# A change to a kernel

A Trainium2 kernel in Tile for eight cores. Each change is traced through the code before it is run; then its result is given, and at the end why.

## The inputs

From the reference program:

~~~python
kernel_name = 'mk_adj_resnorm_d1_adj_r2_68ea5c'
_drawn_inputs = setup_float32
def setup_float32(seed: int=0):
    np.random.seed(seed)
    _w = jnp.asarray
    def _rec_inputs():
        import jax
        import jax.numpy as jnp
        _gk = jax.random.key(0)
        x = -0.0005207 + 1.001 * jax.random.normal(jax.random.fold_in(_gk, 1), (4096, 128), jnp.float32)
        _a = jax.random.bernoulli(jax.random.fold_in(_gk, 2), 0.000976562, (4096, 4096))
        _a = jnp.logical_or(_a, jnp.eye(4096, dtype=bool))
        _af = _a.astype(jnp.float32)
        adj = _af
        return (x, adj)
    x, adj = _rec_inputs()
    def _L0_gnn_setup():
        import jax, jax.numpy as jnp
        import numpy as np
        N = 4096
        D_IN = 128
        D_OUT = 128
        key = jax.random.key(0)
        k_x, k_a, k_w, k_bias = jax.random.split(key, 4)
        x = jax.random.normal(k_x, (N, D_IN), dtype=jnp.float32)
        A_shape = jax.random.randint(k_a, (N, N), 0, 2).astype(jnp.float32)
        A_shape = A_shape.at[jnp.arange(N), jnp.arange(N)].set(1.0)
        lim = 1.0 / np.sqrt(D_IN)
        W = jax.random.uniform(k_w, (D_OUT, D_IN), jnp.float32, -lim, lim)
        bias = jax.random.uniform(k_bias, (D_OUT,), jnp.float32, -lim, lim)
        b = jnp.ones((1,), dtype=jnp.float32)
        return {'x': x, 'A_shape': A_shape, 'W': W, 'bias': bias, 'b': b}
    _L0_gnn_all = _L0_gnn_setup()
    _L0_gnn_in = {k: v for k, v in _L0_gnn_all.items() if k in ('W', 'bias', 'b')}
    del _L0_gnn_all
    return {'x': x, 'adj': adj, 'L0_gnn_W': _L0_gnn_in['W'], 'L0_gnn_bias': _L0_gnn_in['bias'], 'L0_gnn_b': _L0_gnn_in['b']}
def setup_float32(seed=0):
    import zlib
    import numpy as np
    out = dict(_drawn_inputs(seed))
    spreads = {}
    factors = {}
    for name, (base, spread) in spreads.items():
        noise = np.random.default_rng([zlib.crc32(name.encode()), seed]).standard_normal(out[name].shape)
        drawn = base * np.exp(spread * noise) if base else spread * noise
        out[name] = jnp.asarray(drawn.astype(out[name].dtype))
    for name, factor in factors.items():
        out[name] = (out[name] * factor).astype(out[name].dtype)
    return out
def setup_inputs():
    return {k: jnp.asarray(v).astype(jnp.bfloat16) for k, v in setup_float32(0).items()}
~~~

## The kernel

This version passes the check below.

~~~python
from concourse import bass, mybir
import concourse.masks as masks
from concourse.libnrt import PhysicalAddress, get_dma_mask_from_physical, logical_to_physical_core_id
F32 = mybir.dt.float32
I32 = mybir.dt.int32
BF = mybir.dt.bfloat16
ACT = mybir.ActivationFunctionType
ALU = mybir.AluOpType
AX = mybir.AxisListType
N, D, P, B = 4096, 128, 128, 512
DW = D + 2
POOL, SP = mybir.EngineType.Pool, mybir.EngineType.SP
def input_shard_spec():
    return {}
def _route(arm, rank):
    base = arm.logical - arm.logical % 8
    pa = PhysicalAddress.from_phys(logical_to_physical_core_id(base + rank, arm.node_id_4), node_id=arm.node_id_4)
    return pa
def _mask(src, dst):
    return get_dma_mask_from_physical(src.phys, dst.phys)
def kernel(tc, ins, outs):
    nc = tc.nc
    x, adj, W, bias, b = ins["x"], ins["adj"], ins["L0_gnn_W"], ins["L0_gnn_bias"], ins["L0_gnn_b"]
    out = outs[0]
    pid = nc.sync.partition_id()
    off = [nc.sync.snap(((pid + k) % 8) * B) for k in range(5)]
    with (
        tc.sbuf_pool(name="const", bufs=1) as cp,
        tc.sbuf_pool(name="work", bufs=3) as wp,
        tc.psum_pool(name="ps_s", bufs=1) as ps_s,
        tc.psum_pool(name="ps_a", bufs=2) as ps_a,
        tc.psum_pool(name="ps_e", bufs=1) as ps_e,
        tc.psum_pool(name="ps_o", bufs=1) as ps_o,
    ):
        bb = cp.tile([P, 1], BF, name="bb")
        nc.scalar.dma_start(out=bb[:], in_=b[:].partition_broadcast(P))
        xN = cp.tile([P, 4, D], BF, name="xN")
        nc.sync.dma_start(out=xN[:], in_=x[bass.ds(off[0], B), :].rearrange("(t p) d -> p t d", p=P))
        xq, aIJ, aJI = {}, {}, {}
        for k in range(5):
            xq[k] = cp.tile([P, 4, D], BF, name=f"xq{k}")
            aIJ[k] = cp.tile([P, 4, B], BF, name=f"aij{k}")
            if 1 <= k <= 3:
                aJI[k] = cp.tile([P, 4, B], BF, name=f"aji{k}")
        def load_x(k):
            nc.sync.dma_start(out=xq[k][:], in_=x[bass.ds(off[k], B), :].rearrange("(p t) d -> p t d", t=4))
        def load_ij(k):
            nc.sync.dma_start(
                out=aIJ[k][:],
                in_=adj[bass.ds(off[0], B), bass.ds(off[k], B)].rearrange("(t p) j -> p t j", p=P))
        def load_ji(k):
            nc.sync.dma_start(
                out=aJI[k][:],
                in_=adj[bass.ds(off[k], B), bass.ds(off[0], B)].rearrange("(p t) j -> p t j", t=4))
        load_x(1)
        load_ij(1)
        load_x(2)
        load_ji(1)
        load_x(3)
        load_ij(2)
        load_ji(2)
        load_x(4)
        load_x(0)
        load_ij(3)
        load_ji(3)
        load_ij(4)
        load_ij(0)
        wt = cp.tile([P, D], BF, name="wt")
        nc.scalar.dma_start(out=wt[:], in_=W[:, :])
        bias_b = cp.tile([P, D], BF, name="bias_b")
        nc.scalar.dma_start(out=bias_b[:], in_=bias[:].partition_broadcast(P))
        idf = cp.tile([P, P], F32, name="idf")
        masks.make_identity(nc, idf[:])
        idb = cp.tile([P, P], BF, name="idb")
        nc.vector.tensor_copy(out=idb[:], in_=idf[:])
        bs = cp.tile([P, 1], F32, name="bs")
        nc.vector.tensor_scalar(out=bs[:], in0=bb[:], scalar1=0.125, scalar2=None, op0=ALU.mult)
        nc.scalar.preload_act_table(ACT.Sqrt)
        ss = cp.tile([P, 8], F32, name="ss")
        nrm = cp.tile([P, 8], F32, name="nrm")
        rn0 = cp.tile([P, 8], F32, name="rn0")
        sqN = cp.tile([P, 4, D], BF, name="sqN")
        junk = cp.tile([P, D], BF, name="junk")
        nc.vector.tensor_tensor(out=sqN[:], in0=xN[:], in1=xN[:], op=ALU.mult)
        nc.vector.reduce_sum(out=ss[:, 0:4], in_=sqN[:], axis=AX.X)
        for t in range(4):
            nc.scalar.activation(out=junk[:], in_=xq[1][:, t], func=ACT.Square, accum_out=ss[:, 4 + t:5 + t])
        nc.scalar.activation(out=nrm[:], in_=ss[:], func=ACT.Sqrt)
        nc.scalar.preload_act_table(ACT.Exp)
        nc.vector.reciprocal(out=rn0[:], in_=nrm[:])
        xnN = cp.tile([P, 4, D], BF, name="xnN")
        xnq, xnT, x1 = {}, {}, {}
        for k in range(5):
            xnq[k] = cp.tile([P, 4, D], BF, name=f"xnq{k}")
            xnT[k] = cp.tile([P, 4, P], BF, name=f"xnT{k}")
            x1[k] = cp.tile([P, 4, DW], BF, name=f"x1_{k}")
        ownT = cp.tile([P, 4, P], BF, name="ownT")
        x1N = cp.tile([P, 4, DW], BF, name="x1N")
        for t in range(4):
            nc.vector.tensor_scalar(out=xnN[:, t], in0=xN[:, t], scalar1=rn0[:, t:t + 1], scalar2=bs[:, 0:1],
                                    op0=ALU.mult, op1=ALU.mult)
        for t in range(4):
            nc.vector.tensor_scalar(out=xnq[1][:, t], in0=xq[1][:, t], scalar1=rn0[:, 4 + t:5 + t], scalar2=None,
                                    op0=ALU.mult)
        def transpose4(dst, src, copy):
            pt = ps_a.tile([P, 4, P], BF, name="at")
            for q in range(4):
                nc.tensor.transpose(out=pt[:, q], in_=src[:, q], identity=idb[:])
            copy(out=dst[:], in_=pt[:])
        transpose4(ownT, xnN, nc.vector.tensor_copy)
        transpose4(xnT[1], xnq[1], nc.scalar.copy)
        def ones_aug(dst, src):
            nc.gpsimd.memset(dst[:, :, D:DW], 1.0)
            nc.gpsimd.tensor_copy(out=dst[:, :, 0:D], in_=src[:])
        ones_aug(x1[1], xq[1])
        ones_aug(x1N, xN)
        def rsqrt(dst, v, n):
            h = cp.tile([P, n], I32, name=f"nwh{dst.tensor.name}")
            t1 = cp.tile([P, n], F32, name=f"nwt{dst.tensor.name}")
            t2 = cp.tile([P, n], F32, name=f"nwu{dst.tensor.name}")
            nc.vector.tensor_scalar(out=h[:], in0=v.bitcast(I32), scalar1=1, scalar2=None,
                                    op0=ALU.logical_shift_right)
            nc.vector.tensor_scalar(out=dst.bitcast(I32), in0=h[:], scalar1=-1.0, scalar2=float(0x5F3759DF),
                                    op0=ALU.mult, op1=ALU.add)
            for _ in range(3):
                nc.vector.tensor_tensor(out=t1[:], in0=dst, in1=dst, op=ALU.mult)
                nc.vector.scalar_tensor_tensor(out=t2[:], in0=t1[:], scalar=-0.5, in1=v, op0=ALU.mult, op1=ALU.mult)
                nc.vector.scalar_tensor_tensor(out=dst, in0=t2[:], scalar=1.5, in1=dst, op0=ALU.add, op1=ALU.mult)
        def prep(k):
            sq = wp.tile([P, 4, D], BF, name="sq")
            sk = cp.tile([P, 4], F32, name=f"sk{k}")
            rk = cp.tile([P, 4], F32, name=f"rk{k}")
            nc.gpsimd.tensor_tensor(out=sq[:], in0=xq[k][:], in1=xq[k][:], op=ALU.mult)
            nc.vector.reduce_sum(out=sk[:], in_=sq[:], axis=AX.X)
            rsqrt(rk[:], sk[:], 4)
            nc.gpsimd.tensor_tensor(out=xnq[k][:], in0=xq[k][:],
                                    in1=rk[:].unsqueeze(2).to_broadcast([P, 4, D]), op=ALU.mult)
            transpose4(xnT[k], xnq[k], nc.vector.tensor_copy)
            ones_aug(x1[k], xq[k])
        acc = [ps_o.tile([P, 2, DW], F32, name=f"acc{a}") for a in range(2)]
        send = {k: cp.tile([P, 4, DW], BF, name=f"send{k}") for k in (1, 2, 3)}
        recv = {k: cp.tile([P, 4, DW], BF, name=f"recv{k}") for k in (1, 2, 3)}
        first = [True, True]
        def accumulate(it, lhsT, rhs):
            a = it // 2
            nc.tensor.matmul(out=acc[a][:, it % 2], lhsT=lhsT, rhs=rhs, start=first[a], stop=True,
                             skip_group_check=True)
            first[a] = False
        def step(k, half):
            s = ps_s.tile([P, 2, B], F32, name="s")
            for h in range(2):
                nc.tensor.matmul(out=s[:, h], lhsT=xnT[k][:, 2 * half + h],
                                 rhs=ownT[:].rearrange("p t q -> p (t q)"), start=True, stop=True)
            tt = wp.tile([P, 2, B], F32, name="tt")
            nc.scalar.activation(out=tt[:], in_=s[:], func=ACT.Tanh)
            g = wp.tile([P, 2, B], BF, name="g")
            nc.scalar.activation(out=g[:], in_=tt[:], func=ACT.Exp, scale=8.0)
            at = ps_a.tile([P, 2, 4, P], BF, name="at")
            for h in range(2):
                jt = 2 * half + h
                for it in range(4):
                    nc.tensor.transpose(out=at[:, h, it], in_=aIJ[k][:, it].rearrange("p (q t) -> p t q", t=4)[:, jt],
                                        identity=idb[:])
            e1 = wp.tile([P, 2, B], BF, name="e1")
            nc.vector.tensor_tensor(out=e1[:], in0=g[:], in1=at[:].rearrange("p h t q -> p h (t q)"), op=ALU.mult)
            for h in range(2):
                ev = e1[:, h].rearrange("p (q t) -> p t q", t=4)
                for it in range(4):
                    accumulate(it, ev[:, it], x1[k][:, 2 * half + h])
            if k in send:
                e2 = wp.tile([P, 2, B], BF, name="e2")
                nc.vector.tensor_tensor(out=e2[:], in0=g[:], in1=aJI[k][:, 2 * half:2 * half + 2], op=ALU.mult)
                et = ps_e.tile([P, 2, 4, P], BF, name="et")
                for h in range(2):
                    for it in range(4):
                        nc.tensor.transpose(out=et[:, h, it], in_=e2[:, h, it * P:(it + 1) * P], identity=idb[:])
                ets = wp.tile([P, 2, 4, P], BF, name="ets")
                nc.vector.tensor_copy(out=ets[:].rearrange("p h t q -> p (h t q)").bitcast(F32),
                                      in_=et[:].rearrange("p h t q -> p (h t q)").bitcast(F32))
                oj = ps_e.tile([P, 2, DW], F32, name="oj")
                for h in range(2):
                    for it in range(4):
                        nc.tensor.matmul(out=oj[:, h], lhsT=ets[:, h, it], rhs=x1N[:, it],
                                         start=(h == 0 and it == 0), stop=True, skip_group_check=True)
                nc.vector.tensor_copy(out=send[k][:, 2 * half:2 * half + 2], in_=oj[:])
        every = cp.tile([P, 8, 4 * D], BF, name="every")
        mine = cp.tile([P, 4, D], BF, name="mine")
        outv = out.rearrange("(r p t) d -> p r (t d)", r=8, t=4)
        cc_cm = tc.collective(replica_groups=[list(range(8))],
                              shared_outs=[recv[1][:], recv[2][:], recv[3][:], every[:]], sems=4)
        with cc_cm as cc:
            def exchange(k):
                for arm in tc.SwitchCoreId([POOL], n=128):
                    r = arm.logical % 8
                    dst = _route(arm, (r + k) % 8)
                    src = _route(arm, (r - k) % 8)
                    cc.remote_dma(recv[k][:], send[k][:], remote_sem=cc.sems[k - 1], pid=dst.pnc,
                                  routing_id=dst.rid, dma_engine_mask=_mask(arm.pa, dst))
                    cc.wait_inc(cc.sems[k - 1], _mask(src, arm.pa).bit_count(), acquire=[recv[k][:]])
            step(1, 0)
            prep(2)
            step(1, 1)
            exchange(1)
            step(2, 0)
            prep(3)
            step(2, 1)
            exchange(2)
            prep(4)
            step(3, 0)
            step(3, 1)
            exchange(3)
            prep(0)
            step(4, 0)
            step(4, 1)
            step(0, 0)
            step(0, 1)
            for k in (1, 2, 3):
                for it in range(4):
                    accumulate(it, idb[:], recv[k][:, it])
            wp_ = ps_a.tile([P, P], BF, name="at")
            nc.tensor.transpose(out=wp_[:], in_=wt[:], identity=idb[:])
            wT = cp.tile([P, D], BF, name="wT")
            nc.vector.tensor_copy(out=wT[:], in_=wp_[:])
            r0 = cp.tile([P, 4, D], F32, name="r0")
            for it in range(4):
                nc.gpsimd.tensor_tensor(out=r0[:, it], in0=xq[0][:, it], in1=bias_b[:], op=ALU.add)
            rs = cp.tile([P, 4], F32, name="rs")
            u = cp.tile([P, 4, D], BF, name="u")
            nc.vector.tensor_copy(out=u[:, 0:2], in_=acc[0][:, :, 0:D])
            nc.scalar.copy(out=u[:, 2:4], in_=acc[1][:, :, 0:D])
            for a in range(2):
                nc.vector.reciprocal(out=rs[:, 2 * a:2 * a + 2], in_=acc[a][:, :, D])
            up = ps_a.tile([P, 4, P], BF, name="at")
            for it in range(4):
                nc.tensor.transpose(out=up[:, it], in_=u[:, it], identity=idb[:])
            uT = cp.tile([P, 4, P], BF, name="uT")
            nc.vector.tensor_copy(out=uT[:], in_=up[:])
            y = ps_a.tile([P, 4, D], F32, name="at")
            for it in range(4):
                nc.tensor.matmul(out=y[:, it], lhsT=uT[:, it], rhs=wT[:], start=(it == 0), stop=True,
                                 skip_group_check=True)
            r = cp.tile([P, 4, D], F32, name="r")
            st = cp.tile([P, 4, 6], F32, name="st")
            mv = cp.tile([P, 4, 2], F32, name="mv")
            for it in range(4):
                nc.vector.scalar_tensor_tensor(out=r[:, it], in0=y[:, it], scalar=rs[:, it:it + 1], in1=r0[:, it],
                                               op0=ALU.mult, op1=ALU.add)
                nc.vector.bn_stats(out=st[:, it], in_=r[:, it])
                nc.vector.bn_aggr(out=mv[:, it], in_=st[:, it])
            ve = cp.tile([P, 4], F32, name="ve")
            rstd = cp.tile([P, 4], F32, name="rstd")
            nc.vector.tensor_scalar(out=ve[:], in0=mv[:, :, 1], scalar1=1e-5, scalar2=None, op0=ALU.add)
            rsqrt(rstd[:], ve[:], 4)
            for it in range(4):
                nc.vector.tensor_scalar(out=mine[:, it], in0=r[:, it], scalar1=mv[:, it, 0:1],
                                        scalar2=rstd[:, it:it + 1], op0=ALU.subtract, op1=ALU.mult)
            for arm in tc.SwitchCoreId([POOL, SP], n=128):
                rk = arm.logical % 8
                if rk:
                    dst = _route(arm, 0)
                    cc.remote_dma(every[:, rk], mine[:].rearrange("p t d -> p (t d)"), remote_sem=cc.sems[3],
                                  pid=dst.pnc, routing_id=dst.rid, dma_engine_mask=_mask(arm.pa, dst))
                else:
                    tot = sum(_mask(_route(arm, s), arm.pa).bit_count() for s in range(1, 8))
                    cc.wait_inc(cc.sems[3], tot, acquire=[every[:]])
                    nc.sync.dma_start(out=outv[:, 0], in_=mine[:].rearrange("p t d -> p (t d)"))
                    nc.sync.dma_start(out=outv[:, 1:8], in_=every[:, 1:8])
~~~

## The check

Each version is built for the chip and then run in the instruction-level simulator with its race detector on. The run must end, and the outputs must be finite and agree with the reference within bounds. A version can fail by a data race, a semaphore race, a deadlock, NaN or inf, wrong values, a read of memory that it has not written, or a refusal by the build. The simulator fills memory that was never written with NaN and refuses most reads of bytes that still belong to an earlier tile. Tile gives a tile its slot at its first write; tiles of one tag take their slots in the order in which the code first writes them, while other ready work may be reordered; a deadlock over slots is found when the kernel is built. The race detector takes semaphore waits and drains, with what follows from them, as order. Queue order serves between TensorE's matmuls and transposes, except in the row-tile case below; on another engine it does not order a compute instruction's write after an earlier compute instruction's read, whatever the distance. It also counts as data races, when nothing orders them, two engines on one PSUM bank and 32-partition quadrant, reads included; two matmuls from different row tiles of one tiling mode into one bank and quadrant; and two Pool instructions in which different Q7 cores both read or both write the same 16 partitions, the cores being counted from each operand's start partition. A wait on an engine's compute instruction covers its earlier compute instructions. Most reads of SBUF or PSUM bytes last written under another tensor's name are refused, padding included.

## Change 1, to the kernel above

~~~diff
--- before.py
+++ after.py
@@ -18,6 +18,14 @@
     return pa
 def _mask(src, dst):
     return get_dma_mask_from_physical(src.phys, dst.phys)
+ORDER = """
+S0 at0 th0 xt2 at1 xe2 ex0 S1 th1 e2_0 e1_0 ex1 et0 S2 es0 at2 th2 e2_1 oj0 e1_1 xt3 ex2 S3 oc0 xe3 et1 th3 e1_2
+av0 e2_2 at3 ex3 S4 es1 at4 th4 e2_3 et2 e1_3 oj1 ex4 es2 S5 oc1 X1 av1 th5 e1_4 et3 e2_4 oj2 ex5 es3 S6 oc2 at5 th6
+et4 e1_5 xt4 ex6 S7 es4 oj3 xe4 th7 e2_6 at6 oc3 X2 av2 ex7 e1_6 S8 et6 th8 oj4 es6 av4 ex8 oc4 S9 av3 th9 at7 oj6
+ex9 e1_7 av5 oc6 X3 W1 ra1 at8 at9 e1_8 av6 W2 ra2 e1_9 av7 av8 W3 ra3 av9
+""".split()
+STEPS = [(1, 0), (1, 1), (2, 0), (2, 1), (3, 0), (0, 0), (3, 1), (0, 1), (4, 0), (4, 1)]
+LAST = {1: 1, 2: 3, 3: 6}
 def kernel(tc, ins, outs):
     nc = tc.nc
     x, adj, W, bias, b = ins["x"], ins["adj"], ins["L0_gnn_W"], ins["L0_gnn_bias"], ins["L0_gnn_b"]
@@ -26,24 +34,32 @@
     off = [nc.sync.snap(((pid + k) % 8) * B) for k in range(5)]
     with (
         tc.sbuf_pool(name="const", bufs=1) as cp,
-        tc.sbuf_pool(name="work", bufs=3) as wp,
+        tc.sbuf_pool(name="work", bufs=4) as wp,
         tc.psum_pool(name="ps_s", bufs=1) as ps_s,
         tc.psum_pool(name="ps_a", bufs=2) as ps_a,
         tc.psum_pool(name="ps_e", bufs=1) as ps_e,
         tc.psum_pool(name="ps_o", bufs=1) as ps_o,
+        tc.manual_schedule(engines={mybir.EngineType.PE, mybir.EngineType.Activation, mybir.EngineType.DVE,
+                                    mybir.EngineType.Pool, mybir.EngineType.SP}),
     ):
         bb = cp.tile([P, 1], BF, name="bb")
-        nc.scalar.dma_start(out=bb[:], in_=b[:].partition_broadcast(P))
-        xN = cp.tile([P, 4, D], BF, name="xN")
-        nc.sync.dma_start(out=xN[:], in_=x[bass.ds(off[0], B), :].rearrange("(t p) d -> p t d", p=P))
-        xq, aIJ, aJI = {}, {}, {}
-        for k in range(5):
-            xq[k] = cp.tile([P, 4, D], BF, name=f"xq{k}")
-            aIJ[k] = cp.tile([P, 4, B], BF, name=f"aij{k}")
-            if 1 <= k <= 3:
-                aJI[k] = cp.tile([P, 4, B], BF, name=f"aji{k}")
-        def load_x(k):
-            nc.sync.dma_start(out=xq[k][:], in_=x[bass.ds(off[k], B), :].rearrange("(p t) d -> p t d", t=4))
+        wt = cp.tile([P, D], BF, name="wt")
+        bias_r = cp.tile([1, D], BF, name="bias_r")
+        ones_r = cp.tile([1, P], BF, name="ones_r")
+        xN = cp.tile([P, 4, DW], BF, name="xN")
+        xI = cp.tile([P, 4, D], BF, name="xI")
+        xq = {k: cp.tile([P, 4, D], BF, name=f"xq{k}") for k in (1, 2)}
+        x1 = {k: cp.tile([P, 4, DW], BF, name=f"x1_{k}") for k in (1, 2, 3, 4)}
+        x1[0] = xN
+        aIJ = {k: cp.tile([P, 4, B], BF, name=f"aij{k}") for k in range(5)}
+        aJI = {k: cp.tile([P, 4, B], BF, name=f"aji{k}") for k in (1, 2, 3)}
+        eps = cp.tile([P, 1], F32, name="eps")
+        warm = cp.tile([P, B], BF, name="warm")
+        idf = cp.tile([P, P], F32, name="idf")
+        idb = cp.tile([P, P], BF, name="idb")
+        bs = cp.tile([P, 1], F32, name="bs")
+        def rows(k):
+            return x[bass.ds(off[k], B), :].rearrange("(p t) d -> p t d", t=4)
         def load_ij(k):
             nc.sync.dma_start(
                 out=aIJ[k][:],
@@ -52,91 +68,105 @@
             nc.sync.dma_start(
                 out=aJI[k][:],
                 in_=adj[bass.ds(off[k], B), bass.ds(off[0], B)].rearrange("(p t) j -> p t j", t=4))
-        load_x(1)
+        nc.scalar.preload_act_table(ACT.Sqrt)
+        nc.scalar.dma_start(out=bb[:], in_=b[:].partition_broadcast(P))
+        nc.gpsimd.memset(warm[:], 0.0)
+        nc.gpsimd.memset(xN[:, :, D:DW], 1.0)
+        for k in (1, 2, 3, 4):
+            nc.gpsimd.memset(x1[k][:, :, D:DW], 1.0)
+        nc.gpsimd.memset(eps[:], 1e-5)
+        nc.gpsimd.memset(ones_r[:], 1.0)
+        nc.sync.dma_start(out=xN[:, :, 0:D], in_=x[bass.ds(off[0], B), :].rearrange("(t p) d -> p t d", p=P))
+        nc.sync.dma_start(out=xq[1][:], in_=rows(1))
+        nc.sync.dma_start(out=xq[2][:], in_=rows(2))
         load_ij(1)
-        load_x(2)
         load_ji(1)
-        load_x(3)
+        nc.sync.dma_start(out=x1[1][:, :, 0:D], in_=rows(1))
+        nc.sync.dma_start(out=x1[3][:, :, 0:D], in_=rows(3))
         load_ij(2)
         load_ji(2)
-        load_x(4)
-        load_x(0)
+        nc.sync.dma_start(out=x1[2][:, :, 0:D], in_=rows(2))
+        nc.sync.dma_start(out=x1[4][:, :, 0:D], in_=rows(4))
         load_ij(3)
         load_ji(3)
+        load_ij(0)
         load_ij(4)
-        load_ij(0)
-        wt = cp.tile([P, D], BF, name="wt")
-        nc.scalar.dma_start(out=wt[:], in_=W[:, :])
-        bias_b = cp.tile([P, D], BF, name="bias_b")
-        nc.scalar.dma_start(out=bias_b[:], in_=bias[:].partition_broadcast(P))
-        idf = cp.tile([P, P], F32, name="idf")
+        nc.sync.dma_start(out=xI[:], in_=rows(0))
+        nc.sync.dma_start(out=wt[:], in_=W[:, :])
+        nc.sync.dma_start(out=bias_r[:], in_=bias[:].rearrange("(o d) -> o d", o=1))
         masks.make_identity(nc, idf[:])
-        idb = cp.tile([P, P], BF, name="idb")
+        wps = ps_e.tile([P, B], F32, name="oj")
+        for _ in range(9):
+            nc.tensor.matmul(out=wps[:], lhsT=warm[:, 0:P], rhs=warm[:], start=True, stop=True)
         nc.vector.tensor_copy(out=idb[:], in_=idf[:])
-        bs = cp.tile([P, 1], F32, name="bs")
         nc.vector.tensor_scalar(out=bs[:], in0=bb[:], scalar1=0.125, scalar2=None, op0=ALU.mult)
-        nc.scalar.preload_act_table(ACT.Sqrt)
-        ss = cp.tile([P, 8], F32, name="ss")
-        nrm = cp.tile([P, 8], F32, name="nrm")
-        rn0 = cp.tile([P, 8], F32, name="rn0")
-        sqN = cp.tile([P, 4, D], BF, name="sqN")
+        ss = cp.tile([P, 12], F32, name="ss")
+        nrm = cp.tile([P, 12], F32, name="nrm")
+        rn = cp.tile([P, 12], F32, name="rn")
         junk = cp.tile([P, D], BF, name="junk")
-        nc.vector.tensor_tensor(out=sqN[:], in0=xN[:], in1=xN[:], op=ALU.mult)
-        nc.vector.reduce_sum(out=ss[:, 0:4], in_=sqN[:], axis=AX.X)
+        junk2 = cp.tile([P, D], BF, name="junk2")
+        xnN = cp.tile([P, 4, D], BF, name="xnN")
+        xnq = {k: cp.tile([P, 4, D], BF, name=f"xnq{k}") for k in (2, 3, 4)}
+        xnT = {k: cp.tile([P, 4, P], BF, name=f"xnT{k}") for k in range(5)}
+        ownT = cp.tile([P, 4, P], BF, name="ownT")
+        def sq(src, c, eng):
+            for t in ((0, 1) if eng == "a" else (2, 3)):
+                if eng == "a":
+                    nc.scalar.activation(out=junk[:], in_=src[:, t, 0:D], func=ACT.Square,
+                                         accum_out=ss[:, c + t:c + t + 1])
+                else:
+                    nc.vector.scalar_tensor_tensor(out=junk2[:], in0=src[:, t, 0:D], scalar=1.0, in1=src[:, t, 0:D],
+                                                   op0=ALU.mult, op1=ALU.mult, accum_out=ss[:, c + t:c + t + 1])
+        sq(xN, 0, "a")
+        sq(xN, 0, "v")
+        nc.scalar.activation(out=nrm[:, 0:4], in_=ss[:, 0:4], func=ACT.Sqrt)
+        sq(xq[1], 4, "a")
+        sq(xq[1], 4, "v")
+        pt1 = ps_a.tile([P, 4, P], BF, name="at")
         for t in range(4):
-            nc.scalar.activation(out=junk[:], in_=xq[1][:, t], func=ACT.Square, accum_out=ss[:, 4 + t:5 + t])
-        nc.scalar.activation(out=nrm[:], in_=ss[:], func=ACT.Sqrt)
-        nc.scalar.preload_act_table(ACT.Exp)
-        nc.vector.reciprocal(out=rn0[:], in_=nrm[:])
-        xnN = cp.tile([P, 4, D], BF, name="xnN")
-        xnq, xnT, x1 = {}, {}, {}
-        for k in range(5):
-            xnq[k] = cp.tile([P, 4, D], BF, name=f"xnq{k}")
-            xnT[k] = cp.tile([P, 4, P], BF, name=f"xnT{k}")
-            x1[k] = cp.tile([P, 4, DW], BF, name=f"x1_{k}")
-        ownT = cp.tile([P, 4, P], BF, name="ownT")
-        x1N = cp.tile([P, 4, DW], BF, name="x1N")
+            nc.tensor.transpose(out=pt1[:, t], in_=xq[1][:, t], identity=idb[:])
+        sq(xq[2], 8, "a")
+        nc.vector.reciprocal(out=rn[:, 0:4], in_=nrm[:, 0:4])
+        pt0 = ps_a.tile([P, 4, P], BF, name="at")
         for t in range(4):
-            nc.vector.tensor_scalar(out=xnN[:, t], in0=xN[:, t], scalar1=rn0[:, t:t + 1], scalar2=bs[:, 0:1],
-                                    op0=ALU.mult, op1=ALU.mult)
+            nc.vector.tensor_scalar(out=xnN[:, t], in0=xN[:, t, 0:D], scalar1=rn[:, t:t + 1], scalar2=None,
+                                    op0=ALU.mult)
+            nc.tensor.transpose(out=pt0[:, t], in_=xnN[:, t], identity=idb[:])
+        nc.vector.tensor_scalar(out=ownT[:], in0=pt0[:], scalar1=bs[:, 0:1], scalar2=None, op0=ALU.mult)
+        sq(xq[2], 8, "v")
+        nc.scalar.activation(out=nrm[:, 4:12], in_=ss[:, 4:12], func=ACT.Sqrt)
+        nc.scalar.preload_act_table_set("exp_and_others")
+        nc.vector.tensor_copy(out=xnT[1][:], in_=pt1[:])
+        nc.vector.reciprocal(out=rn[:, 4:12], in_=nrm[:, 4:12])
+        nc.vector.tensor_copy(out=xnT[0][:], in_=pt0[:])
         for t in range(4):
-            nc.vector.tensor_scalar(out=xnq[1][:, t], in0=xq[1][:, t], scalar1=rn0[:, 4 + t:5 + t], scalar2=None,
+            nc.vector.tensor_scalar(out=xnq[2][:, t], in0=xq[2][:, t], scalar1=rn[:, 8 + t:9 + t], scalar2=None,
                                     op0=ALU.mult)
-        def transpose4(dst, src, copy):
-            pt = ps_a.tile([P, 4, P], BF, name="at")
-            for q in range(4):
-                nc.tensor.transpose(out=pt[:, q], in_=src[:, q], identity=idb[:])
-            copy(out=dst[:], in_=pt[:])
-        transpose4(ownT, xnN, nc.vector.tensor_copy)
-        transpose4(xnT[1], xnq[1], nc.scalar.copy)
-        def ones_aug(dst, src):
-            nc.gpsimd.memset(dst[:, :, D:DW], 1.0)
-            nc.gpsimd.tensor_copy(out=dst[:, :, 0:D], in_=src[:])
-        ones_aug(x1[1], xq[1])
-        ones_aug(x1N, xN)
-        def rsqrt(dst, v, n):
-            h = cp.tile([P, n], I32, name=f"nwh{dst.tensor.name}")
-            t1 = cp.tile([P, n], F32, name=f"nwt{dst.tensor.name}")
-            t2 = cp.tile([P, n], F32, name=f"nwu{dst.tensor.name}")
-            nc.vector.tensor_scalar(out=h[:], in0=v.bitcast(I32), scalar1=1, scalar2=None,
-                                    op0=ALU.logical_shift_right)
-            nc.vector.tensor_scalar(out=dst.bitcast(I32), in0=h[:], scalar1=-1.0, scalar2=float(0x5F3759DF),
-                                    op0=ALU.mult, op1=ALU.add)
-            for _ in range(3):
-                nc.vector.tensor_tensor(out=t1[:], in0=dst, in1=dst, op=ALU.mult)
-                nc.vector.scalar_tensor_tensor(out=t2[:], in0=t1[:], scalar=-0.5, in1=v, op0=ALU.mult, op1=ALU.mult)
-                nc.vector.scalar_tensor_tensor(out=dst, in0=t2[:], scalar=1.5, in1=dst, op0=ALU.add, op1=ALU.mult)
         def prep(k):
-            sq = wp.tile([P, 4, D], BF, name="sq")
+            s2 = wp.tile([P, 4, D], F32, name="sq")
             sk = cp.tile([P, 4], F32, name=f"sk{k}")
             rk = cp.tile([P, 4], F32, name=f"rk{k}")
-            nc.gpsimd.tensor_tensor(out=sq[:], in0=xq[k][:], in1=xq[k][:], op=ALU.mult)
-            nc.vector.reduce_sum(out=sk[:], in_=sq[:], axis=AX.X)
-            rsqrt(rk[:], sk[:], 4)
-            nc.gpsimd.tensor_tensor(out=xnq[k][:], in0=xq[k][:],
-                                    in1=rk[:].unsqueeze(2).to_broadcast([P, 4, D]), op=ALU.mult)
-            transpose4(xnT[k], xnq[k], nc.vector.tensor_copy)
-            ones_aug(x1[k], xq[k])
+            t1 = cp.tile([P, 4], F32, name=f"t1{k}")
+            xs = x1[k][:, :, 0:D]
+            nc.gpsimd.tensor_tensor(out=s2[:], in0=xs, in1=xs, op=ALU.mult)
+            w = D
+            while w > 1:
+                w //= 2
+                o = s2[:, :, 0:w] if w > 1 else sk[:].unsqueeze(2)
+                nc.gpsimd.tensor_tensor(out=o, in0=s2[:, :, 0:w], in1=s2[:, :, w:2 * w], op=ALU.add)
+            nc.gpsimd.tensor_scalar(out=t1[:].bitcast(I32), in0=sk[:].bitcast(I32),
+                                    scalar1=1, scalar2=None, op0=ALU.logical_shift_right)
+            nc.gpsimd.tensor_scalar(out=rk[:].bitcast(I32), in0=t1[:].bitcast(I32), scalar1=-1.0,
+                                    scalar2=float(0x5F3759DF), op0=ALU.mult, op1=ALU.add)
+            for _ in range(3):
+                nc.gpsimd.tensor_tensor(out=t1[:], in0=rk[:], in1=rk[:], op=ALU.mult)
+                nc.gpsimd.tensor_tensor(out=t1[:], in0=t1[:], in1=sk[:], op=ALU.mult)
+                nc.gpsimd.tensor_scalar(out=t1[:], in0=t1[:], scalar1=-0.5, scalar2=1.5, op0=ALU.mult, op1=ALU.add)
+                nc.gpsimd.tensor_tensor(out=rk[:], in0=rk[:], in1=t1[:], op=ALU.mult)
+            nc.gpsimd.tensor_tensor(out=xnq[k][:], in0=xs, in1=rk[:].unsqueeze(2).to_broadcast([P, 4, D]),
+                                    op=ALU.mult)
+        prep(3)
+        prep(4)
         acc = [ps_o.tile([P, 2, DW], F32, name=f"acc{a}") for a in range(2)]
         send = {k: cp.tile([P, 4, DW], BF, name=f"send{k}") for k in (1, 2, 3)}
         recv = {k: cp.tile([P, 4, DW], BF, name=f"recv{k}") for k in (1, 2, 3)}
@@ -146,122 +176,155 @@
             nc.tensor.matmul(out=acc[a][:, it % 2], lhsT=lhsT, rhs=rhs, start=first[a], stop=True,
                              skip_group_check=True)
             first[a] = False
-        def step(k, half):
-            s = ps_s.tile([P, 2, B], F32, name="s")
+        T = {}
+        def op_S(n):
+            k, half = STEPS[n]
+            T["s", n] = s = ps_s.tile([P, 2, B], F32, name="s")
             for h in range(2):
                 nc.tensor.matmul(out=s[:, h], lhsT=xnT[k][:, 2 * half + h],
                                  rhs=ownT[:].rearrange("p t q -> p (t q)"), start=True, stop=True)
-            tt = wp.tile([P, 2, B], F32, name="tt")
-            nc.scalar.activation(out=tt[:], in_=s[:], func=ACT.Tanh)
-            g = wp.tile([P, 2, B], BF, name="g")
+        def op_th(n):
+            k, half = STEPS[n]
+            s = T.pop(("s", n))
+            T["tt", n] = tt = wp.tile([P, 2, B], F32, name="tt")
+            if k == 1:
+                for h in range(2):
+                    c = 4 + 2 * half + h
+                    nc.scalar.activation(out=tt[:, h], in_=s[:, h], func=ACT.Tanh, scale=rn[:, c:c + 1])
+            else:
+                nc.scalar.activation(out=tt[:], in_=s[:], func=ACT.Tanh)
+        def op_ex(n):
+            tt = T.pop(("tt", n))
+            T["g", n] = g = wp.tile([P, 2, B], BF, name="g")
             nc.scalar.activation(out=g[:], in_=tt[:], func=ACT.Exp, scale=8.0)
-            at = ps_a.tile([P, 2, 4, P], BF, name="at")
+        def op_at(n):
+            k, half = STEPS[n]
+            T["at", n] = at = ps_a.tile([P, 2, 4, P], BF, name="at")
             for h in range(2):
                 jt = 2 * half + h
                 for it in range(4):
-                    nc.tensor.transpose(out=at[:, h, it], in_=aIJ[k][:, it].rearrange("p (q t) -> p t q", t=4)[:, jt],
-                                        identity=idb[:])
-            e1 = wp.tile([P, 2, B], BF, name="e1")
-            nc.vector.tensor_tensor(out=e1[:], in0=g[:], in1=at[:].rearrange("p h t q -> p h (t q)"), op=ALU.mult)
+                    src = aIJ[k][:, it, jt * P:(jt + 1) * P] if k == 0 else \
+                        aIJ[k][:, it].rearrange("p (q t) -> p t q", t=4)[:, jt]
+                    nc.tensor.transpose(out=at[:, h, it], in_=src, identity=idb[:])
+        def op_e1_(n):
+            at = T.pop(("at", n))
+            T["e1", n] = e1 = wp.tile([P, 2, B], BF, name="e1")
+            nc.vector.tensor_tensor(out=e1[:], in0=T["g", n][:], in1=at[:].rearrange("p h t q -> p h (t q)"),
+                                    op=ALU.mult)
+        def op_av(n):
+            k, half = STEPS[n]
+            e1 = T.pop(("e1", n))
+            for pr in range(2):
+                for h in range(2):
+                    ev = e1[:, h].rearrange("p (q t) -> p t q", t=4)
+                    for it in (2 * pr, 2 * pr + 1):
+                        accumulate(it, ev[:, it], x1[k][:, 2 * half + h])
+        def op_e2_(n):
+            k, half = STEPS[n]
+            T["e2", n] = e2 = wp.tile([P, 2, B], BF, name="e2")
+            nc.vector.tensor_tensor(out=e2[:], in0=T["g", n][:], in1=aJI[k][:, 2 * half:2 * half + 2], op=ALU.mult)
+        def op_et(n):
+            e2 = T.pop(("e2", n))
+            T["et", n] = et = ps_e.tile([P, 2, 4, P], BF, name="et")
             for h in range(2):
-                ev = e1[:, h].rearrange("p (q t) -> p t q", t=4)
                 for it in range(4):
-                    accumulate(it, ev[:, it], x1[k][:, 2 * half + h])
-            if k in send:
-                e2 = wp.tile([P, 2, B], BF, name="e2")
-                nc.vector.tensor_tensor(out=e2[:], in0=g[:], in1=aJI[k][:, 2 * half:2 * half + 2], op=ALU.mult)
-                et = ps_e.tile([P, 2, 4, P], BF, name="et")
-                for h in range(2):
-                    for it in range(4):
-                        nc.tensor.transpose(out=et[:, h, it], in_=e2[:, h, it * P:(it + 1) * P], identity=idb[:])
-                ets = wp.tile([P, 2, 4, P], BF, name="ets")
-                nc.vector.tensor_copy(out=ets[:].rearrange("p h t q -> p (h t q)").bitcast(F32),
-                                      in_=et[:].rearrange("p h t q -> p (h t q)").bitcast(F32))
-                oj = ps_e.tile([P, 2, DW], F32, name="oj")
-                for h in range(2):
-                    for it in range(4):
-                        nc.tensor.matmul(out=oj[:, h], lhsT=ets[:, h, it], rhs=x1N[:, it],
-                                         start=(h == 0 and it == 0), stop=True, skip_group_check=True)
-                nc.vector.tensor_copy(out=send[k][:, 2 * half:2 * half + 2], in_=oj[:])
-        every = cp.tile([P, 8, 4 * D], BF, name="every")
-        mine = cp.tile([P, 4, D], BF, name="mine")
+                    nc.tensor.transpose(out=et[:, h, it], in_=e2[:, h, it * P:(it + 1) * P], identity=idb[:])
+        def op_es(n):
+            et = T.pop(("et", n))
+            T["ets", n] = ets = wp.tile([P, 2, 4, P], BF, name="ets")
+            nc.vector.tensor_copy(out=ets[:].rearrange("p h t q -> p (h t q)").bitcast(F32),
+                                  in_=et[:].rearrange("p h t q -> p (h t q)").bitcast(F32))
+        def op_oj(n):
+            ets = T.pop(("ets", n))
+            T["oj", n] = oj = ps_e.tile([P, 2, DW], F32, name="oj")
+            for h in range(2):
+                for it in range(4):
+                    nc.tensor.matmul(out=oj[:, h], lhsT=ets[:, h, it], rhs=xN[:, it],
+                                     start=(h == 0 and it == 0), stop=True, skip_group_check=True)
+        def op_oc(n):
+            k, half = STEPS[n]
+            nc.vector.tensor_copy(out=send[k][:, 2 * half:2 * half + 2], in_=T.pop(("oj", n))[:])
+        def op_xt(k):
+            T["xt", k] = pt = ps_a.tile([P, 4, P], BF, name="at")
+            for q in range(4):
+                nc.tensor.transpose(out=pt[:, q], in_=xnq[k][:, q], identity=idb[:])
+        def op_xe(k):
+            nc.vector.tensor_copy(out=xnT[k][:], in_=T.pop(("xt", k))[:])
+        every = cp.tile([P, 2, 8, 2 * D], BF, name="every")
+        mine = cp.tile([P, 2, 2 * D], BF, name="mine")
         outv = out.rearrange("(r p t) d -> p r (t d)", r=8, t=4)
         cc_cm = tc.collective(replica_groups=[list(range(8))],
-                              shared_outs=[recv[1][:], recv[2][:], recv[3][:], every[:]], sems=4)
+                              shared_outs=[recv[1][:], recv[2][:], recv[3][:], every[:, 0], every[:, 1]], sems=5)
         with cc_cm as cc:
-            def exchange(k):
+            def op_X(k):
                 for arm in tc.SwitchCoreId([POOL], n=128):
-                    r = arm.logical % 8
-                    dst = _route(arm, (r + k) % 8)
-                    src = _route(arm, (r - k) % 8)
+                    dst = _route(arm, (arm.logical % 8 + k) % 8)
                     cc.remote_dma(recv[k][:], send[k][:], remote_sem=cc.sems[k - 1], pid=dst.pnc,
                                   routing_id=dst.rid, dma_engine_mask=_mask(arm.pa, dst))
+            def op_W(k):
+                for arm in tc.SwitchCoreId([POOL], n=128):
+                    src = _route(arm, (arm.logical % 8 - k) % 8)
                     cc.wait_inc(cc.sems[k - 1], _mask(src, arm.pa).bit_count(), acquire=[recv[k][:]])
-            step(1, 0)
-            prep(2)
-            step(1, 1)
-            exchange(1)
-            step(2, 0)
-            prep(3)
-            step(2, 1)
-            exchange(2)
-            prep(4)
-            step(3, 0)
-            step(3, 1)
-            exchange(3)
-            prep(0)
-            step(4, 0)
-            step(4, 1)
-            step(0, 0)
-            step(0, 1)
-            for k in (1, 2, 3):
+            def op_ra(k):
                 for it in range(4):
                     accumulate(it, idb[:], recv[k][:, it])
+            fns = dict(S=op_S, th=op_th, ex=op_ex, at=op_at, e1_=op_e1_, av=op_av, e2_=op_e2_, et=op_et, es=op_es,
+                       oj=op_oj, oc=op_oc, xt=op_xt, xe=op_xe, X=op_X, W=op_W, ra=op_ra)
+            for tok in ORDER:
+                cut = -1
+                fns[tok[:cut]](int(tok[cut:]))
+            nc.scalar.preload_act_table(ACT.Sqrt)
             wp_ = ps_a.tile([P, P], BF, name="at")
             nc.tensor.transpose(out=wp_[:], in_=wt[:], identity=idb[:])
             wT = cp.tile([P, D], BF, name="wT")
-            nc.vector.tensor_copy(out=wT[:], in_=wp_[:])
-            r0 = cp.tile([P, 4, D], F32, name="r0")
-            for it in range(4):
-                nc.gpsimd.tensor_tensor(out=r0[:, it], in0=xq[0][:, it], in1=bias_b[:], op=ALU.add)
-            rs = cp.tile([P, 4], F32, name="rs")
-            u = cp.tile([P, 4, D], BF, name="u")
-            nc.vector.tensor_copy(out=u[:, 0:2], in_=acc[0][:, :, 0:D])
-            nc.scalar.copy(out=u[:, 2:4], in_=acc[1][:, :, 0:D])
-            for a in range(2):
-                nc.vector.reciprocal(out=rs[:, 2 * a:2 * a + 2], in_=acc[a][:, :, D])
-            up = ps_a.tile([P, 4, P], BF, name="at")
-            for it in range(4):
-                nc.tensor.transpose(out=up[:, it], in_=u[:, it], identity=idb[:])
-            uT = cp.tile([P, 4, P], BF, name="uT")
-            nc.vector.tensor_copy(out=uT[:], in_=up[:])
-            y = ps_a.tile([P, 4, D], F32, name="at")
-            for it in range(4):
-                nc.tensor.matmul(out=y[:, it], lhsT=uT[:, it], rhs=wT[:], start=(it == 0), stop=True,
-                                 skip_group_check=True)
-            r = cp.tile([P, 4, D], F32, name="r")
+            nc.scalar.copy(out=wT[:], in_=wp_[:])
+            y = ps_s.tile([P, 2, B], F32, name="s")
+            rs = cp.tile([P, 2, 2], F32, name="rs")
             st = cp.tile([P, 4, 6], F32, name="st")
             mv = cp.tile([P, 4, 2], F32, name="mv")
-            for it in range(4):
-                nc.vector.scalar_tensor_tensor(out=r[:, it], in0=y[:, it], scalar=rs[:, it:it + 1], in1=r0[:, it],
-                                               op0=ALU.mult, op1=ALU.add)
-                nc.vector.bn_stats(out=st[:, it], in_=r[:, it])
-                nc.vector.bn_aggr(out=mv[:, it], in_=st[:, it])
-            ve = cp.tile([P, 4], F32, name="ve")
-            rstd = cp.tile([P, 4], F32, name="rstd")
-            nc.vector.tensor_scalar(out=ve[:], in0=mv[:, :, 1], scalar1=1e-5, scalar2=None, op0=ALU.add)
-            rsqrt(rstd[:], ve[:], 4)
-            for it in range(4):
-                nc.vector.tensor_scalar(out=mine[:, it], in0=r[:, it], scalar1=mv[:, it, 0:1],
-                                        scalar2=rstd[:, it:it + 1], op0=ALU.subtract, op1=ALU.mult)
-            for arm in tc.SwitchCoreId([POOL, SP], n=128):
-                rk = arm.logical % 8
-                if rk:
-                    dst = _route(arm, 0)
-                    cc.remote_dma(every[:, rk], mine[:].rearrange("p t d -> p (t d)"), remote_sem=cc.sems[3],
-                                  pid=dst.pnc, routing_id=dst.rid, dma_engine_mask=_mask(arm.pa, dst))
-                else:
-                    tot = sum(_mask(_route(arm, s), arm.pa).bit_count() for s in range(1, 8))
-                    cc.wait_inc(cc.sems[3], tot, acquire=[every[:]])
-                    nc.sync.dma_start(out=outv[:, 0], in_=mine[:].rearrange("p t d -> p (t d)"))
-                    nc.sync.dma_start(out=outv[:, 1:8], in_=every[:, 1:8])
+            sd = cp.tile([P, 2, 2], F32, name="sd")
+            rstd = cp.tile([P, 2, 2], F32, name="rstd")
+            for a in range(2):
+                for q in range(2):
+                    nc.tensor.matmul(out=y[:, a, q * D:(q + 1) * D], lhsT=idb[:], rhs=xI[:, 2 * a + q],
+                                     start=(q == 0), stop=True, skip_group_check=True)
+                    nc.tensor.matmul(out=y[:, a, q * D:(q + 1) * D], lhsT=ones_r[:], rhs=bias_r[:],
+                                     start=False, stop=True, skip_group_check=True)
+            us, ups = [], []
+            for a in range(2):
+                nc.vector.reciprocal(out=rs[:, a], in_=acc[a][:, :, D])
+                u = wp.tile([P, 2, D], BF, name="u")
+                nc.vector.tensor_tensor(out=u[:], in0=acc[a][:, :, 0:D],
+                                        in1=rs[:, a].unsqueeze(2).to_broadcast([P, 2, D]), op=ALU.mult)
+                up = ps_a.tile([P, 2, P], BF, name="at")
+                for q in range(2):
+                    nc.tensor.transpose(out=up[:, q], in_=u[:, q], identity=idb[:])
+                uT = wp.tile([P, 2, P], BF, name="uT")
+                nc.scalar.copy(out=uT[:], in_=up[:])
+                for q in range(2):
+                    nc.tensor.matmul(out=y[:, a, q * D:(q + 1) * D], lhsT=uT[:, q], rhs=wT[:], start=False,
+                                     stop=True, skip_group_check=True)
+            for a in range(2):
+                for q in range(2):
+                    t = 2 * a + q
+                    nc.vector.bn_stats(out=st[:, t], in_=y[:, a, q * D:(q + 1) * D])
+                    nc.vector.bn_aggr(out=mv[:, t], in_=st[:, t])
+                nc.scalar.activation(out=sd[:, a], in_=mv[:, 2 * a:2 * a + 2, 1], func=ACT.Sqrt, bias=eps[:])
+                nc.vector.reciprocal(out=rstd[:, a], in_=sd[:, a])
+                for q in range(2):
+                    t = 2 * a + q
+                    nc.vector.tensor_scalar(out=mine[:, a, q * D:(q + 1) * D], in0=y[:, a, q * D:(q + 1) * D],
+                                            scalar1=mv[:, t, 0:1], scalar2=rstd[:, a, q:q + 1],
+                                            op0=ALU.subtract, op1=ALU.mult)
+                for arm in tc.SwitchCoreId([POOL, SP], n=128):
+                    rk = arm.logical % 8
+                    if rk:
+                        dst = _route(arm, 0)
+                        cc.remote_dma(every[:, a, rk], mine[:, a], remote_sem=cc.sems[3 + a],
+                                      pid=dst.pnc, routing_id=dst.rid, dma_engine_mask=_mask(arm.pa, dst))
+                    else:
+                        tot = sum(_mask(_route(arm, s), arm.pa).bit_count() for s in range(1, 8))
+                        cc.wait_inc(cc.sems[3 + a], tot, acquire=[every[:, a]])
+                        c0 = slice(a * 2 * D, (a + 1) * 2 * D)
+                        nc.sync.dma_start(out=outv[:, 0, c0], in_=mine[:, a])
+                        nc.sync.dma_start(out=outv[:, 1:8, c0], in_=every[:, a, 1:8])
~~~

### Trace

1. Inventory in diff order.
   - `ORDER`, `STEPS` and `LAST` are new module data; `LAST` is never read.
   - `work` goes from 3 to 4 bufs, and `tc.manual_schedule` covers five engines.
   - Tiles: `xN` widens to DW, and `xI`, `bias_r`, `ones_r`, `eps`, `warm` are new. `x1[k]` is loaded by DMA and `x1[0] = xN`.
   - Preamble: nine warm-up matmuls into tag `oj`, sums of squares split over ACT and DVE, `pt1`/`pt0` in tag `at`, and `prep` wholly on Pool.
   - `step` is split into token functions; `exchange` is split into `X` and `W`.
   - Tail: `y` moves to tag `s`, bias and residual become matmuls, and the output goes in two halves on `sems[3 + a]` with `sems=5`.

2. PSUM space. `s` is [P,2,512] F32, 4096 B, two banks. `at` is 2048 B times 2 bufs, two banks. `et` and `oj` take one each; `wps` at 512 x 4 = 2048 B still fits one. `acc0` and `acc1` take one each. The total is 8 of 8. SBUF growth is small: `work` is roughly 60 KiB and the adjacency tiles 32 KiB, far below 208 KiB.

3. Token parsing. `fns[tok[:cut]](int(tok[cut:]))` with `cut = -1` splits "e2_0" into `e2_` and 0, and "S9" into `S` and 9. Every index is one digit. Each `T.pop` needs its producer earlier: "et0" follows "e2_0", "es0" follows "et0", "oj4" follows "es4", "oc6" follows "oj6", "e1_9" follows "at9". "av4" precedes "av3", but "e1_3" and "e1_4" come before both. No key is missing.

4. Data order. S2 needs `xnT[2]`, and "xe2" precedes it. S4 is (3,0), after "xe3"; S8 is (4,0), after "xe4"; S5 and S7 are k=0, whose `xnT[0]` is copied in the preamble. X1 follows oc0 and oc1, X2 follows oc2 and oc3, X3 follows oc4 and oc6. Both halves of each `send[k]` are written before departure.

5. Can the two `at` slots deadlock under fixed queues? First writes run pt1, pt0, at0, xt2, at1, at2, xt3, at3, at4, at5, xt4, at6, at7, at8, at9, wp_, up, up. The odd place is at1: it is written before "xe2" and "e1_0", the readers of the two live tiles. PE stands at at1. DVE's next is xe2, which needs only xt2, already issued. Under strict rotation the needed release is e1_0, which needs g0 from ex0, th0, S0, all ahead of at1; th1 (needing S1) sits behind ex0 on ACT. Neither choice makes a cycle. Later, at2 follows e1_0, xt3 follows e1_1, at3 follows e1_2 and xe3, at4 finds xt3 and at2 released, xt4 follows e1_4, at6 follows xe4, and at8/at9 follow e1_7. The per-engine reading of `manual_schedule` is not printed; its `engines=` argument is consistent with it.

6. Other rings. `s` alternates S n, th n strictly through th9, then `y`. `et`: et1 after es0, et2 after es1, et3 after es2, et4 after es3, et6 after es4. `oj`: oj1 after oc0, oj2 after oc1, oj3 after oc2, oj4 after oc3, oj6 after oc4. `e1` has four slots: e1_4 waits av0, e1_5 av1, e1_6 av2, e1_7 av4, and each av is earlier in `ORDER`. `g`: ex6 reuses g2 after e1_2 and e2_2. `ets`: es6, the sixth, reuses after oj1. All drain.

7. Preamble values. `sq(xN, 0, ...)` fills ss columns 0,1 on ACT and 2,3 on DVE; columns 4..7 and 8..11 likewise. The two `nrm` reads cover just those. Is `accum_out` on `scalar_tensor_tensor` a sum? The builder's text is not printed; the intended meaning gives the row's sum of squares, into F32. `junk` and `junk2` are never read.

8. Layout for k=0. `xN` uses "(t p)", so `xnT[0]`, `x1[0]` and `src = aIJ[k][:, it, jt * P:(jt + 1) * P]` must all use j = jt*128 + p; they do. `xnT[0]` is taken from `pt0` before the b/8 factor, and `ownT` carries `bs`, so the factor enters once. For k=1, `xnT[1]` is raw x and Tanh applies `scale=rn[:, c:c + 1]` with c = 4 + 2*half + h, the norm of j = 4p+t on the output partition. The exponent argument matches the earlier kernel.

9. `prep` on Pool. w runs 64, 32, ..., 2 in place; at w=1 the output is `sk`. Inputs 0:w and w:2w are disjoint. All operands are SBUF and start at partition 0, so each Q7 core keeps its own partitions. Is a shift on int32 legal on Pool? The Trainium skill does not say that it is not; this is an unprinted builder rule and a residual risk. The constant 0x5F3759DF only needs fp32 accuracy, and three Newton steps repair it. Pool produces xnq3 and xnq4 without awaiting PE.

10. Unwritten bytes. `xN[:, :, D:DW]` and each `x1[k]` tail get 1.0 from Pool, and columns 0:D come from DMA. `xq` exists for 1 and 2, the only ones read. `xnq` holds 2, 3, 4, all written. `every[:, a, 0]` is unwritten, but the store reads `1:8`.

11. `acc` groups. The first matmul of `acc[a]` has start, clearing its bank; it = 1 or 3 then overwrites where bits are clear. In `op_av` pr=0 touches only acc0, pr=1 only acc1. `ra` adds the received rows, and av9 ends. DVE alone reads acc.

12. Tail `y`. Bank a: q=0 identity matmul starts, bias adds; q=1 has `start=False` on cleared bits, so it overwrites, then adds. The W product adds on top. `ones_r` x `bias_r` has K=1 at row 0; it shares the starting row of the full matmuls, so it is not a second row tile of one mode. Could DVE reading y bank 0 meet PE? PE's remaining writes go to bank 1, and ACT reads only `up`. `u` already carries 1/rowsum, so u·W + x + bias equals the former sum. `xI` is "(p t)", matching `ev`. `mv` and `eps` feed Sqrt, replacing Newton's rsqrt.

13. Exchange. Every core issues X1, X2, X3 on Pool before W1, so no core withholds a send while waiting. Each k has its own semaphore with one sender. For the output, `sems[3]` and `sems[4]` keep halves apart, and `tot` counts seven senders each; a sender's half 1 cannot fill half 0's count. SP's stores follow the acquire of `every[:, a]`.

14. Weighing. The riskiest access is at1 taking an `at` slot before its release is written in the code; xe2, needing only xt2, closes it. Remaining doubt lies in unprinted builder rules: the Pool shift, `accum_out` and `preload_act_table_set`. No fault follows from the printed lines, so a pass is forecast; failing that, a build refusal.

Verdict before the run: it passes the check (chance of passing: 77 in 100).

### Result

The version was refused by the build.

~~~text
AssertionError: tensor_scalar on nc.gpsimd: op0=logical_shift_right and op1=bypass must each be one of bypass, add, subtract, mult, max, min, is_equal, is_gt, is_ge, is_le, is_lt, the Pool engine's TENSOR_SCALAR op set (neuron-cc: NCC_IXCG966 "Instruction engine check failed (Pool)"; a bit-vector op pair is a Vector-engine-only form there, NCC_IBIR766). not_equal and the bit-vector ops run on nc.vector.tensor_scalar; divide, pow, mod and abs_max on neither engine's tensor_scalar
~~~

## Trying a fix

Step 9 left the Pool shift open; the message settles it. In `prep`, `nc.gpsimd.tensor_scalar` carries `op0=logical_shift_right`, outside Pool's TENSOR_SCALAR set. The repair moves the seed's two int32-view lines to `nc.vector`, where the passing kernel's `rsqrt` ran them. Pool's other `tensor_scalar` uses mult and add, both listed.

~~~diff
--- before.py
+++ after.py
@@ -155,7 +155,7 @@
                 o = s2[:, :, 0:w] if w > 1 else sk[:].unsqueeze(2)
                 nc.gpsimd.tensor_tensor(out=o, in0=s2[:, :, 0:w], in1=s2[:, :, w:2 * w], op=ALU.add)
-            nc.gpsimd.tensor_scalar(out=t1[:].bitcast(I32), in0=sk[:].bitcast(I32),
+            nc.vector.tensor_scalar(out=t1[:].bitcast(I32), in0=sk[:].bitcast(I32),
                                     scalar1=1, scalar2=None, op0=ALU.logical_shift_right)
-            nc.gpsimd.tensor_scalar(out=rk[:].bitcast(I32), in0=t1[:].bitcast(I32), scalar1=-1.0,
+            nc.vector.tensor_scalar(out=rk[:].bitcast(I32), in0=t1[:].bitcast(I32), scalar1=-1.0,
                                     scalar2=float(0x5F3759DF), op0=ALU.mult, op1=ALU.add)
             for _ in range(3):
~~~

Both seed operations then have the engine, dtypes and constants of the passing `rsqrt`. The new handoffs are `sk` from Pool to DVE and `rk` back. Pool's additions need only loaded rows, and DVE's earlier work needs nothing from `prep`, so no cycle arises under manual order. No tile is added. A second fault could still show behind the refusal, mainly in the untested token order over the two `at` slots or in the tail. Chance of passing: 72 in 100.

The patched version passed the check.

The run confirms that the build accepts the two lines on `nc.vector` and that the handoffs between Pool and DVE hold in the check; the patched version was not run on a chip. The patch cures the fault. It gives up the part that kept `prep` wholly on Pool. The second move was not needed for the message, as mult and add are listed for Pool; no run tested either line alone.

## Why change 1 failed

The message itself supplies the rule: Pool's `tensor_scalar` has its own operation set, and a bit-vector operation is a form for the Vector engine. The shift is such an operation; the omitted second one, a bypass, is allowed. The first call to reach the line is `prep(3)`.

Before the change, `rsqrt` ran this shift on `nc.vector`, and that engine protected it. The change moved the arithmetic to Pool and kept the shift as it was.

On a chip. The build refuses this version, so no program exists and nothing reaches a chip.

The trace in hindsight. Step 9 stood at the failing line, asked "Is a shift on int32 legal on Pool?" and noted only a residual risk. Absence of a prohibition was weighed almost as permission. The printed code gave a sign: the old `rsqrt` ran this shift on `nc.vector`, and the diff changes its engine. The Trainium skill, in its page on DVE scalar operands and raw-bit mode, describes exact logical shifts as a mode of the Vector engine. The exact list was not printed before the run, but the doubt deserved more weight in step 14, which did name a refusal as the alternative.

Step 14 called `at1` the riskiest access; the new Pool shift was. Step 5 also errs in placing `ex0` ahead of `at1`: `ORDER` reads `at1 xe2 ex0`. No cycle follows, since `ex0` is in the ACT queue and needs only `th0`, whose input `S0` does come before `at1`. The patched version passed with this order unchanged.

Step 13 also misreads the waits: `cc.wait_inc` by default holds no engine, so the call itself does not make Pool wait at `W1`. Later accesses to the `acquire` buffers wait. Its conclusion that sends are not withheld still holds.

To carry over. When a change moves a `tensor_scalar` from the Vector engine to Pool, check each `op0` and `op1` against Pool's own set; a logical shift is outside it, while mult and add are inside.
